# A change to a kernel

A Trainium2 kernel in raw Bass. Each change is traced through the code before it is run; then its result is given, and at the end why.

## The inputs

From the reference program:

~~~python
kernel_name = 'mk_conv_seq_d1_conv_nchw256_r4_8aa79f'
~~~

The reference program's inputs, by name, type and shape:

~~~text
x: float32 [16, 64, 16, 16]
L0_conv_norm1_g: float32 [64]
L0_conv_norm1_b: float32 [64]
L0_conv_in_w: float32 [192, 64]
L0_conv_in_b: float32 [192]
L0_conv_out_w: float32 [64, 64]
L0_conv_out_b: float32 [64]
L0_conv_proj_w: float32 [64, 64]
L0_conv_proj_b: float32 [64]
L0_conv_norm2_g: float32 [64]
L0_conv_norm2_b: float32 [64]
L0_conv_fc1_w: float32 [256, 64]
L0_conv_fc1_b: float32 [256]
L0_conv_fc2_w: float32 [64, 256]
L0_conv_fc2_b: float32 [64]
~~~

## The kernel

This version passes the check below. Parts that the changes do not touch are left out, as marked.

~~~python
from contextlib import ExitStack
import numpy as np
import concourse.bass as bass
from concourse import mybir
F32 = mybir.dt.float32
BF16 = mybir.dt.bfloat16
ALU = mybir.AluOpType
ACT = mybir.ActivationFunctionType
AX = mybir.AxisListType
B, C, HH, WW = 16, 64, 16, 16
WIN, SHIFT = 8, 4
HEADS = 8
D = C // HEADS
HIDDEN = 4 * C
EPS = 1e-6
P = 128
TOK = HH * WW
TILES = B // 2
L = WIN * WIN
BLK = TOK // P
GRP = BLK * 2
SLOTS = 4
RG = SLOTS * D
M2 = HIDDEN // P
STEP = 2 * TOK
STEPS = TILES // 2
ALL = TILES * TOK
QB = 4
VB = 5
AHEAD = 3
NV = 10
B1, BQK, QS, BV, OUTB, PROJB, B2, FC2B, FC1B = 0, 1, 2, 3, 4, 5, 6, 7, 8
E_VEC = 0
E_SEL = E_VEC + NV
E_SPREAD = E_SEL + 6
E_ONES = E_SPREAD + 24
E_SLOT = E_ONES + 32
E_ROW = E_SLOT + SLOTS
E_G1 = E_ROW + 2
E_IN = E_G1 + 2
EARLY = E_IN + 3 * C
LATE = HIDDEN + M2 * C + 2 * P + C
def swin_block_kernel(nc, x_tok_d, x_ch_d, early_d, ident_d, late_d, out_d):
    ctx = ExitStack()
    with ctx:
        def sb(name, shape, dtype=F32):
            return ctx.enter_context(nc.sbuf_tensor(name, shape, dtype))
        def bank(name, n=1):
            return ctx.enter_context(nc.psum_tensor(name, [P, n, 512], F32))
        def sem(name):
            return ctx.enter_context(nc.semaphore(name))
# ... lines 52 to 61 left out
        ones2 = early[:, E_ONES:E_ONES + 32]
        slot_mask = early[:, E_SLOT:E_SLOT + SLOTS]
        row_mask = early[:, E_ROW:E_ROW + 2]
        g1 = early[:, E_G1:E_G1 + 1]
# ... lines 66 to 87 left out
        rstd1 = sb("rstd1", [P, 2, GRP])
        minus_half = sb("minus_half", [P, GRP])
        xhat = sb("xhat", [P, 2, TOK])
        xn = sb("xn", [P, 2, TOK])
        qk = sb("qk", [P, QB, 2, TOK])
        masked = sb("masked", [P, QB, SLOTS, 2, TOK])
        vz = sb("vz", [P, VB, 2, BLK, HEADS, 4 * D])
        row_max = sb("row_max", [P, 2, 32])
        max_t = sb("max_t", [P, 2, 32])
        max_x = sb("max_x", [P, 2, 2, 2 * TOK], BF16)
        probs = sb("probs", [P, 2, 1024])
        sums = sb("sums", [P, 16, 32])
        recip = sb("recip", [P, 16, 2])
        attn_tok = sb("attn_tok", [P, 16, 16])
        attn = sb("attn", [P, TOK])
        y_both = sb("y_both", [P, 2, ALL])
        y_all = y_both[:, 0, :]
        y_sq = y_both[:, 1, :]
        y_mean = sb("y_mean", [P, L])
        y_msq = sb("y_msq", [P, L])
        y_var_row = sb("y_var_row", [P, L])
        y_var = sb("y_var", [P, BLK, 32])
        rstd2 = sb("rstd2", [P, BLK, 2])
        rstd2_x = sb("rstd2_x", [P, 2, BLK, P])
        z_all = sb("z_all", [P, ALL])
        hidden = sb("hidden", [P, 2, M2, 2, STEP])
        result = sb("result", [P, 2, STEP])
        ps_s = bank("ps_s", 2)
        ps_t = bank("ps_t", 2)
        ps_m = bank("ps_m", 2)
        ps_u = bank("ps_u")
        ps_o = bank("ps_o")
        early_loaded = sem("early_loaded")
        ident_loaded = sem("ident_loaded")
        late_loaded = sem("late_loaded")
        xch_loaded = sem("xch_loaded")
        zeros_set = sem("zeros_set")
        half_set = sem("half_set")
        mean_w_set = sem("mean_w_set")
        masked_zeroed = [sem(f"masked_zeroed{i}") for i in range(QB)]
        vz_zeroed = sem("vz_zeroed")
        vz_zeroed_act = sem("vz_zeroed_act")
        vz_zeroed_dve = sem("vz_zeroed_dve")
        vz_set = sem("vz_set")
        bias_product_done = sem("bias_product_done")
        b_qk_made = sem("b_qk_made")
        w_in_scaled = sem("w_in_scaled")
        w_in_mean_done = sem("w_in_mean_done")
        w_qkv_made = sem("w_qkv_made")
        minus_sel_made = sem("minus_sel_made")
        late_products_done = sem("late_products_done")
        late_weights_made = sem("late_weights_made")
        w_fc1_scaled = sem("w_fc1_scaled")
        w_fc1_mean_done = sem("w_fc1_mean_done")
        w_fc1_made = sem("w_fc1_made")
        x_stats_done = sem("x_stats_done")
        x_moments_done = sem("x_moments_done")
        x_var_done = sem("x_var_done")
        x_rstd_done = sem("x_rstd_done")
        x_scaled = sem("x_scaled")
        x_first_var_done = sem("x_first_var_done")
        x_first_scaled = sem("x_first_scaled")
        x_transposed = sem("x_transposed")
        xn_copied = sem("xn_copied")
        qk_projected = sem("qk_projected")
        v_projected = sem("v_projected")
        qk_first_copied = sem("qk_first_copied")
        qk_copied = sem("qk_copied")
        v_copied = sem("v_copied")
        k_masked_dve = sem("k_masked_dve")
        k_masked_act = sem("k_masked_act")
        q_masked_act = sem("q_masked_act")
        k_masked = [sem(f"k_masked{i}") for i in range(QB)]
        q_masked = [sem(f"q_masked{i}") for i in range(QB)]
        q_pair_masked = [sem(f"q_pair_masked{i}") for i in range((TILES - QB) // 2)]
        scores_done = sem("scores_done")
        max_found = sem("max_found")
        max_split = sem("max_split")
        max_transposed = sem("max_transposed")
        max_spread = sem("max_spread")
        scores_shifted = sem("scores_shifted")
        probs_done = sem("probs_done")
        values_weighed = sem("values_weighed")
        sums_transposed = sem("sums_transposed")
        recip_done = sem("recip_done")
        attn_scaled = sem("attn_scaled")
        attn_done = sem("attn_done")
        out_projected = sem("out_projected")
        y_done = sem("y_done")
        y_squared = sem("y_squared")
        y_summed = sem("y_summed")
        y_mean_done = sem("y_mean_done")
        y_var_row_done = sem("y_var_row_done")
        y_msq_done = sem("y_msq_done")
        y_var_done = sem("y_var_done")
        y_rstd_done = sem("y_rstd_done")
        y_rstd_wide = sem("y_rstd_wide")
        y_rstd_spread = sem("y_rstd_spread")
        z_done = sem("z_done")
        fc1_done = sem("fc1_done")
        gelu_done = sem("gelu_done")
        fc2_done = sem("fc2_done")
        result_done = sem("result_done")
        xtok_loaded = [sem(f"xtok_loaded{i}") for i in range(4)]
        stored = [sem(f"stored{s}") for s in range(STEPS)]
        XTOK = [(0, 1), (1, 2), (2, 4), (4, 8)]
        def bf16_high(ap):
            return ap.bitcast(BF16).rearrange("q (i b) -> q i b", b=2)[:, :, 1]
        def xtok_load(k):
            return next(i for i, (a, b) in enumerate(XTOK) if a <= k < b)
        def tile_ok(k):
            return 0 <= k < TILES
        def tokens(k):
            return slice(k * TOK, (k + 1) * TOK)
        def score_bank(k, w):
            return ps_t if k == 0 and w == 1 else ps_s
        def scores_t_bank(k, w):
            return ps_m if k >= TILES - 3 and w == 1 else ps_t
        def store_parts(s):
            return [(0, STEP // 2), (STEP // 2, STEP)] if s == STEPS - 1 else [(0, STEP)]
        def spread_bank(k):
            if k < TILES - 4:
                return ps_m[:, 1, :]
            return (ps_u[:, 0, 0:], ps_u[:, 0, TOK:], ps_o[:, 0, 0:], ps_o[:, 0, TOK:])[k - TILES + 4]
        def fc1_bank(s, m):
            return (ps_s, ps_t, ps_m)[(2 * s + m) % 3]
        def fc2_bank(s, a=0):
            return ps_o if s == 2 else ps_m if a else ps_u
        block = ctx.enter_context(nc.Block())
        @block.sync
        def _(sp):
            def mask_queries_of_pair(k):
                b = k % QB
                sp.wait_ge(qk_copied, k + 2)
                sp.wait_ge(scores_shifted, 2 * (k + 1 - QB) + 2)
                for h in range(SLOTS):
                    sp.dma_start(masked[C + h:P:SLOTS, b:b + 2, h], qk[h:C:SLOTS, b:b + 2]).then_inc(q_pair_masked[k // 2 - 2], 16)
            def mask_heads(k, dst, src, done, heads=SLOTS):
                b = k % QB
                sp.wait_ge(qk_copied, k + 1)
                if k < QB:
                    sp.wait_ge(masked_zeroed[k], 1)
                else:
                    sp.wait_ge(scores_shifted, 2 * (k - QB) + 2)
                for h in range(heads):
                    sp.dma_start(masked[dst + h:dst + C:SLOTS, b, h], qk[src + h:src + C:SLOTS, b]).then_inc(done, 16)
            for i, (a, b) in enumerate(XTOK[:2]):
                sp.dma_start(x_tok[:, a * TOK:b * TOK], x_tok_d[:, a * TOK:b * TOK]).then_inc(xtok_loaded[i], 16)
            mask_heads(0, C, 0, q_masked[0], 2)
            for k in range(1, TILES):
                if k < QB or k % 2 == 0:
                    mask_heads(k, 0, C, k_masked[k % QB], 2 if k in (1, 2) else SLOTS)
                if k < QB:
                    mask_heads(k, C, 0, q_masked[k])
                elif k % 2:
                    mask_queries_of_pair(k - 1)
                    mask_heads(k, 0, C, k_masked[k % QB])
            for s in range(STEPS):
                for i, (a, b) in enumerate(store_parts(s)):
                    sp.wait_ge(result_done, s + 1 + i)
                    sp.dma_start(out_d[:, s * STEP + a:s * STEP + b], result[:, s % 2, a:b]).then_inc(stored[s], 16)
            for s in range(STEPS):
                sp.wait_ge(stored[s], 16 * len(store_parts(s)))
        @block.tensor
        def _(pe):
            def warm_up(products, ps=ps_t):
                for _ in range(products):
                    nc.tensor.matmul(ps[:, 0, 0:P], zeros[:], zeros[:], start=True, stop=True)
            def x_transpose(k):
                if k == 0:
                    pe.wait_ge(x_first_scaled, 1)
                    pe.wait_ge(ident_loaded, 16)
                else:
                    pe.wait_ge(x_scaled, k)
                if k >= 1:
                    pe.wait_ge(v_copied, 2 * k)
                for n in range(BLK):
                    ins = nc.tensor.transpose(ps_m[:, 0, n * P:(n + 1) * P],
                                              xhat[:, k % 2, n * P:(n + 1) * P], ident)
                ins.then_inc(x_transposed, 1)
            def project_qk(k):
                pe.wait_ge(xn_copied, k + 1)
                if k >= 2 * AHEAD + 1:
                    pe.wait_ge(z_done, k - 2 * AHEAD)
                for w in range(2):
                    r = slice(C * w, C * w + C)
                    for s in range(2):
                        ins = nc.tensor.matmul(ps_m[C * s:C * s + C, w, 0:TOK], w_qkv[r, C * s:C * s + C],
                                               xn[r, k % 2, :], start=True, stop=True, tile_position=(C * w, C * s))
                ins.then_inc(qk_projected, 1)
            def project_v(k):
                if k == 0:
                    pe.wait_ge(qk_copied, 1)
                for n in range(BLK):
                    for w in range(2):
                        r = slice(C * w, C * w + C)
                        for u in range(2):
                            t = slice((2 * n + u) * L, (2 * n + u + 1) * L)
                            ins = nc.tensor.matmul(ps_m[C * u:C * u + C, w, TOK + n * C:TOK + (n + 1) * C],
                                                   xn[r, k % 2, t], w_qkv[r, 2 * C:3 * C],
                                                   start=True, stop=True, tile_position=(C * w, C * u))
                ins.then_inc(v_projected, 1)
            def project_qkv(k):
                project_qk(k)
                project_v(k)
            def score_unit(ps, base, stationary, k, w, n, g, u):
                b = k % QB
                r = base + RG * g
                t = slice((2 * n + u) * L, (2 * n + u + 1) * L)
                o = L * (u if base else u ^ g)
                return nc.tensor.matmul(ps[o:o + L, g, n * TOK:(n + 1) * TOK], qk[r:r + RG, b, w, t],
                                        masked[r:r + RG, b, :, w, t], start=(n == 0), stop=True,
                                        skip_group_check=True, tile_position=(r, o))
            def scores_ready(k, w):
                if k == 0:
                    pe.wait_ge(k_masked_dve, w + 1)
                    pe.wait_ge(k_masked_act, w + 1)
                elif w == 0:
                    pe.wait_ge(k_masked[k % QB], 64 * (k // QB) + (0, 32, 32, 64)[k % QB])
                if k in (1, 2) and w == 0:
                    pe.wait_ge(k_masked_dve, 2 + k)
                if k >= 1:
                    pe.wait_ge(max_found, 2 * k + w)
            def scores_t_ready(k, w):
                if w == 0:
                    if k < QB:
                        pe.wait_ge(q_masked[k], 64 if k else 32)
                    elif k % 2 == 0:
                        pe.wait_ge(q_pair_masked[k // 2 - 2], 64)
                if k == 0:
                    pe.wait_ge(q_masked_act, w + 1)
                if k + w == 0:
                    pe.wait_ge(max_found, 2)
                if k + w >= 1 and scores_t_bank(k, w) is ps_t:
                    pe.wait_ge(probs_done, 2 * k + w - (k > TILES - 3))
                if scores_t_bank(k, w) is ps_m:
                    pe.wait_ge(z_done, k - 3)
                    if k == TILES - 3:
                        pe.wait_ge(v_copied, 2 * TILES)
                    else:
                        pe.wait_ge(probs_done, 2 * k)
            def scores(k, w):
                scores_ready(k, w)
                for n in range(BLK):
                    for g in range(2):
                        for u in range(2):
                            ins = score_unit(score_bank(k, w), 0, qk, k, w, n, g, u)
                ins.then_inc(scores_done, 1)
            def scores_both(k, w, j, v):
                scores_ready(k, w)
                scores_t_ready(j, v)
                for n in range(BLK):
                    for g in range(2):
                        for u in range(2):
                            ins = score_unit(ps_s, 0, qk, k, w, n, g, u)
                    if n == BLK - 1:
                        ins.then_inc(scores_done, 1)
                    for g in range(2):
                        for u in range(2):
                            score_unit(scores_t_bank(j, v), C, qk, j, v, n, g, u)
            def scores_t(j, w):
                scores_t_ready(j, w)
                for n in range(BLK):
                    for g in range(2):
                        for u in range(2):
                            score_unit(scores_t_bank(j, w), C, qk, j, w, n, g, u)
            def shift_scores(k, w):
                pe.wait_ge(max_spread, 2 * k + w + 1)
                if k + w == 0:
                    pe.wait_ge(minus_sel_made, 1)
                for e in range(2 if k == 0 else 1):
                    for g in range(2):
                        for u in range(2):
                            r = L * (u ^ g)
                            t = scores_t_bank(k, w)[L * u:L * u + L, g, :]
                            if k == 0:
                                ins = nc.tensor.matmul(t.rearrange("q (c e i) -> q c e i", c=8, e=2)[:, :, e, :],
                                                       minus_sel[r:r + L, 2 * e + g, :],
                                                       max_x[r:r + L, 0, w, 0:TOK].rearrange("q (c i) -> q c i", c=8),
                                                       start=False, stop=True, skip_group_check=True, tile_position=(r, L * u))
                            else:
                                ins = nc.tensor.matmul(t, minus_sel[r:r + L, 4 + g, :], max_x[r:r + L, k % 2, w, :],
                                                       start=False, stop=True, skip_group_check=True, tile_position=(r, L * u))
                ins.then_inc(scores_shifted, 1)
            def weigh_values(k, w):
                pe.wait_ge(probs_done, 2 * k + w + 1)
                if w == 0:
# ... lines 375 to 377 left out
                    if k in (0, VB - 1):
                        pe.wait_ge(vz_set, 4 if k else 2)
                u5 = ps_u[:, 0, :].rearrange("q (w n e g i) -> q w n e g i", w=2, n=BLK, e=2, g=2)
                for g in range(2):
# ... lines 382 to 388 left out
            def project_out(k):
                pe.wait_ge(attn_done, k + 1)
                if k == 0:
                    pe.wait_ge(late_weights_made, 6)
                    pe.wait_ge(w_fc1_made, 1)
                if k >= 1:
                    pe.wait_ge(y_var_row_done, k)
                for j in range(4):
                    u, c = j // 2, 32 * (j % 2)
                    ins = nc.tensor.matmul(ps_o[32 * j:32 * j + 32, 0, 0:TOK], w_out[:, u, c:c + 32], attn[:],
                                           start=True, stop=True, tile_position=(0, 32 * j))
                ins.then_inc(out_projected, 1)
            def y_sum(k):
                pe.wait_ge(y_done, k + 1)
                pe.wait_ge(y_squared, k + 1)
                for j in range(4):
                    c = k * TOK + L * j
                    ins = nc.tensor.matmul(ps_o[32 * j:32 * j + 32, 0, 0:2 * L], ones2, y_both[:, :, c:c + L],
                                           start=True, stop=True, tile_position=(0, 32 * j))
                ins.then_inc(y_summed, 1)
# ... lines 409 to 453 left out
            def late_products_out():
                pe.wait_ge(late_loaded, 16)
                pe.wait_ge(b_qk_made, 1)
                nc.tensor.matmul(ps_o[:, 0, 0:C], out_w_x, proj_w_t, start=True, stop=True)
                for w in range(2):
                    nc.tensor.matmul(ps_o[C * w:C * w + C, 0, C:C + 1], proj_w_t, vec[0:C, OUTB:OUTB + 1],
                                     start=True, stop=True)
            def late_products_bias():
                for m in range(M2):
                    nc.tensor.matmul(ps_o[:, 0, C + 1 + m:C + 2 + m], w_fc1_t[0:C, m * P:(m + 1) * P],
                                     vec[0:C, B2:B2 + 1], start=True, stop=True)
                nc.tensor.matmul(ps_o[:, 0, C + 3:C + 4], w_v_x, vec[0:C, B1:B1 + 1],
                                 start=True, stop=True).then_inc(late_products_done, 1)
            def fc1_mean():
                pe.wait_ge(w_fc1_scaled, 1)
                nc.tensor.matmul(ps_o[:, 0, TOK:2 * TOK], mean_w[:], w_fc1_s[:],
                                 start=True, stop=True).then_inc(w_fc1_mean_done, 1)
            def bias_of_v():
                pe.wait_ge(late_weights_made, 5)
                for w in range(2):
                    ins = nc.tensor.matmul(ps_o[C * w:C * w + C, 0, C + 4:C + 5], w_out[:, 0, :], b_v[:],
                                           start=True, stop=True)
                ins.then_inc(late_products_done, 1)
# ... lines 477 to 489 left out
            def slot(t):
                more = tile_ok(t + 1)
                if more:
                    scores_both(t + 1, 0, t, 0)
                else:
                    scores_t(t, 0)
                if t == 1:
# ... lines 497 to 507 left out
                if more:
                    scores_both(t + 1, 1, t, 1)
                else:
                    scores_t(t, 1)
                shift_scores(t, 1)
# ... lines 513 to 522 left out
            warm_up(8)
            pe.wait_ge(early_loaded, 16)
            nc.tensor.matmul(ps_o[:, 0, 0:1], w_in_t[0:C, 0:2 * C], vec[0:C, B1:B1 + 1],
                             start=True, stop=True).then_inc(bias_product_done, 1)
# ... lines 527 to 569 left out
        def _(dve):
            def groups(ap):
                return ap.rearrange("q (n c) -> q n c", n=GRP)
            def ln1_stats(k):
                b = k % 2
                dve.wait_ge(xtok_loaded[xtok_load(k)], 16)
                if k >= 3:
                    dve.wait_ge(x_var_done, k - 2)
                for n in range(GRP):
                    c = k * TOK + n * C
                    nc.vector.bn_stats(stats1[:, b, n, :], x_tok[:, c:c + C]).then_inc(x_stats_done, 1)
                dve.wait_ge(x_stats_done, GRP * k + GRP)
                for n in range(GRP):
                    ins = nc.vector.bn_aggr(mv1[:, b, n, :], stats1[:, b, n, :])
                ins.then_inc(x_moments_done, 1)
            def ln1_var_first():
                dve.wait_ge(x_moments_done, 1)
                nc.vector.tensor_scalar(var1[:, 0, :], mv1[:, 0, :, 1], EPS, None, op0=ALU.add).then_inc(x_first_var_done, 1)
            def ln1_scale_first():
                dve.wait_ge(x_rstd_done, 1)
                nc.vector.tensor_tensor(groups(xhat[:, 0, :]), groups(x_tok[:, tokens(0)]),
                                        rstd1[:, 0, :].unsqueeze(2).to_broadcast([P, GRP, C]),
                                        op=ALU.mult).then_inc(x_first_scaled, 1)
            def find_max(k, w):
                dve.wait_ge(scores_done, 2 * k + w + 1)
                if k >= 1:
                    dve.wait_ge(max_transposed, 2 * k + w - 1)
                nc.vector.tensor_reduce(row_max[:, w, 0:16],
                                        score_bank(k, w)[:].rearrange("q g (h j) -> q (g h) j", j=L),
                                        axis=AX.X, op=ALU.max).then_inc(max_found, 1)
            def split_max(k, w):
                dve.wait_ge(max_found, 2 * k + w + 1)
                nc.vector.tensor_tensor(row_max[:, w, 16:32], row_max[:, w, 0:16], bf16_high(row_max[:, w, 0:16]),
                                        op=ALU.subtract).then_inc(max_split, 1)
            def transpose_max(k, w):
                dve.wait_ge(max_split, 2 * k + w + 1)
                if k >= 1:
                    dve.wait_ge(max_spread, 2 * k + w - 1)
                nc.vector.transpose(max_t[:, w, :], row_max[:, w, :]).then_inc(max_transposed, 1)
            def transpose_sums(k):
                dve.wait_ge(values_weighed, 2 * k + 2)
                if k >= 1:
                    dve.wait_ge(attn_scaled, k)
                nc.vector.transpose(sums[:].rearrange("q n r -> q (n r)"), ps_u[:, 0, :]).then_inc(sums_transposed, 1)
            def invert_sums(k):
                dve.wait_ge(sums_transposed, k + 1)
                nc.vector.reciprocal(recip[:], sums[:, :, 2 * D:2 * D + 2]).then_inc(recip_done, 1)
            def scale_attn(k):
                dve.wait_ge(recip_done, k + 1)
                if k >= 1:
                    dve.wait_ge(attn_done, k)
                nc.vector.tensor_tensor(attn_tok[:].rearrange("q n (u d) -> q n u d", u=2),
                                        sums[:, :, 0:2 * D].rearrange("q n (u d) -> q n u d", u=2),
                                        recip[:].unsqueeze(3).to_broadcast([P, 16, 2, D]),
                                        op=ALU.mult).then_inc(attn_scaled, 1)
            def transpose_attn(k):
                dve.wait_ge(attn_scaled, k + 1)
                if k >= 1:
                    dve.wait_ge(out_projected, k)
                nc.vector.transpose(attn[:], attn_tok[:].rearrange("q n e -> q (n e)")).then_inc(attn_done, 1)
            def residual(k):
                dve.wait_ge(out_projected, k + 1)
                if k == 0:
                    dve.wait_ge(xch_loaded, 16)
                    dve.wait_ge(late_weights_made, 6)
                nc.vector.scalar_tensor_tensor(y_all[:, tokens(k)], ps_o[:, 0, 0:TOK], b_out[:, 0:1], x_ch[:, tokens(k)],
                                               op0=ALU.add, op1=ALU.add).then_inc(y_done, 1)
            def ln2_var(k):
                if k >= TILES - 2:
                    dve.wait_ge(y_summed, k + 1)
                    dve.wait_ge(y_var_row_done, k)
                    nc.vector.tensor_copy(y_mean[:], ps_o[:, 0, 0:L]).then_inc(y_mean_done, 1)
                    dve.wait_ge(y_mean_done, k - TILES + 3)
                    nc.vector.tensor_tensor(y_msq[:], y_mean[:], y_mean[:], op=ALU.mult).then_inc(y_msq_done, 1)
                dve.wait_ge(y_msq_done, k + 1)
                if k >= 1:
                    dve.wait_ge(y_var_done, k)
                nc.vector.scalar_tensor_tensor(y_var_row[:], ps_o[:, 0, L:2 * L], EPS, y_msq[:],
                                               op0=ALU.add, op1=ALU.subtract).then_inc(y_var_row_done, 1)
                dve.wait_ge(y_var_row_done, k + 1)
                if k >= 1:
                    dve.wait_ge(y_rstd_done, k)
                nc.vector.transpose(y_var[:].rearrange("q b r -> q (b r)"), y_var_row[:]).then_inc(y_var_done, 1)
            def ln2_scale(k):
                dve.wait_ge(y_rstd_spread, k + 2 if k in (TILES - 4, TILES - 2) else k + 1)
                nc.vector.tensor_tensor(z_all[:, tokens(k)].rearrange("q (j b i) -> q j b i", j=4, b=BLK),
                                        y_all[:, tokens(k)].rearrange("q (j b i) -> q j b i", j=4, b=BLK),
                                        spread_bank(k)[:, 0:TOK].rearrange("q (b j i) -> q j b i", j=4, b=BLK),
                                        op=ALU.mult).then_inc(z_done, 1)
            def mask_k_first(w):
                if w == 0:
                    dve.wait_ge(qk_first_copied, 1)
                else:
                    dve.wait_ge(qk_copied, 1)
                for h in range(3):
                    ins = nc.vector.tensor_scalar(masked[0:C, 0, h, w], qk[C:P, 0, w], slot_mask[C:P, h:h + 1], None,
                                                  op0=ALU.mult)
                ins.then_inc(k_masked_dve, 1)
            def late_weights():
                dve.wait_ge(late_products_done, 1)
                for u in range(2):
                    nc.vector.tensor_scalar(w_out[:, u, :], ps_o[:, 0, 0:C], row_mask[:, u:u + 1], None,
                                            op0=ALU.mult).then_inc(late_weights_made, 1)
                nc.vector.tensor_tensor(b_fc1[:], ps_o[:, 0, C + 1:C + 1 + M2], vec[:, FC1B:FC1B + M2],
                                        op=ALU.add).then_inc(late_weights_made, 1)
                nc.vector.tensor_tensor(b_out[:], ps_o[:, 0, C:C + 1], vec[:, PROJB:PROJB + 1],
                                        op=ALU.add).then_inc(late_weights_made, 1)
                nc.vector.tensor_tensor(b_v[:], ps_o[:, 0, C + 3:C + 4], vec[:, BV:BV + 1],
                                        op=ALU.add).then_inc(late_weights_made, 1)
            def late_bias():
                dve.wait_ge(late_weights_made, 5)
                dve.wait_ge(late_products_done, 2)
                nc.vector.tensor_tensor(b_out[:], b_out[:], ps_o[:, 0, C + 4:C + 5], op=ALU.add).then_inc(late_weights_made, 1)
                dve.wait_ge(w_fc1_mean_done, 1)
                dve.wait_ge(w_fc1_scaled, 1)
                nc.vector.tensor_tensor(w_fc1[:], w_fc1_s[:], ps_o[:, 0, TOK:2 * TOK],
                                        op=ALU.subtract).then_inc(w_fc1_made, 1)
            def set_ones(first, last):
                v = vz[:, first:last].rearrange("q b w n h e -> q (b w n h) e")
                for u in range(2):
                    nc.vector.memset(v[L * u:L * u + L, :, 2 * D + u:2 * D + u + 1], 1.0).then_inc(vz_set, 1)
            def spread_max_first(w):
                dve.wait_ge(max_transposed, w + 1)
                nc.vector.tensor_tensor(max_x[:, 0, w, 0:TOK].rearrange("q (c i) -> q c i", c=8),
                                        bf16_high(max_t[:, w, :]).unsqueeze(1).to_broadcast([P, 8, 32]),
                                        spread8.unsqueeze(2).to_broadcast([P, 8, 32]),
                                        op=ALU.mult).then_inc(max_spread, 1)
            def mask_k_half(k):
                dve.wait_ge(qk_copied, k + 1)
                dve.wait_ge(masked_zeroed[k], 1)
                for h in (2, 3):
                    ins = nc.vector.tensor_scalar(masked[0:C, k, h], qk[C:P, k], slot_mask[C:P, h:h + 1], None,
                                                  op0=ALU.mult)
                ins.then_inc(k_masked_dve, 1)
            def finish(s):
                dve.wait_ge(y_done, 2 * s + 2)
                if s >= 2:
                    dve.wait_ge(stored[s - 2], 16)
                for i, (a, b) in enumerate(store_parts(s)):
                    dve.wait_ge(fc2_done, s + 1 + i)
                    nc.vector.scalar_tensor_tensor(result[:, s % 2, a:b], fc2_bank(s, a)[:, 0, a:b], vec[:, FC2B:FC2B + 1],
                                                   y_all[:, s * STEP + a:s * STEP + b],
                                                   op0=ALU.add, op1=ALU.add).then_inc(result_done, 1)
            def slot(t):
                if AHEAD < t < TILES - 2:
                    ln2_scale(t - AHEAD - 1)
                if tile_ok(t - AHEAD):
                    ln2_var(t - AHEAD)
                if tile_ok(t + 1):
                    find_max(t + 1, 0)
                if t >= TILES - 2:
                    ln2_scale(t - AHEAD - 1)
                if t == 0:
                    mask_k_half(2)
                if t >= 1 and tile_ok(t + AHEAD + 2):
                    ln1_stats(t + AHEAD + 2)
                if tile_ok(t - 1):
                    transpose_sums(t - 1)
                if tile_ok(t + 1):
                    split_max(t + 1, 0)
                if tile_ok(t - 2):
                    residual(t - 2)
                if tile_ok(t + 1):
                    transpose_max(t + 1, 0)
                if tile_ok(t - 1):
# ... lines 735 to 753 left out
            nc.vector.memset(mean_w[:], 1.0 / P).then_inc(mean_w_set, 1)
            nc.vector.memset(masked[:, 0].rearrange("q h w t -> q (h w t)"), 0.0).then_inc(masked_zeroed[0], 1)
            nc.vector.memset(vz[:, 1].rearrange("q w n h e -> q (w n h e)"), 0.0).then_inc(vz_zeroed_dve, 1)
            ln1_stats(0)
            ln1_var_first()
            dve.wait_ge(early_loaded, 16)
            nc.vector.tensor_scalar(w_scaled[:, 0:C], w_in_t[:, 0:C], g1, float(D) ** -0.5,
                                    op0=ALU.mult, op1=ALU.mult)
            nc.vector.tensor_scalar(w_scaled[:, C:3 * C], w_in_t[:, C:3 * C], g1, None,
                                    op0=ALU.mult).then_inc(w_in_scaled, 1)
            ln1_stats(1)
            ln1_scale_first()
# ... lines 766 to 769 left out
            nc.vector.tensor_scalar(b_qk[:], ps_o[:, 0, 0:1], vec[:, BQK:BQK + 1], vec[:, QS:QS + 1],
                                    op0=ALU.add, op1=ALU.mult).then_inc(b_qk_made, 1)
            ln1_stats(2)
            ln1_stats(3)
            mask_k_first(0)
            mask_k_first(1)
            find_max(0, 0)
            find_max(0, 1)
# ... lines 778 to 810 left out
        def _(act):
            def copy_xn(k):
                act.wait_ge(x_transposed, k + 1)
                if k >= 2:
                    act.wait_ge(v_projected, k - 1)
                nc.scalar.activation(xn[:, k % 2, :], ps_m[:, 0, 0:TOK], ACT.Copy).then_inc(xn_copied, 1)
            def copy_qk(k):
                act.wait_ge(v_projected, k + 1)
                if k >= QB:
                    act.wait_ge(scores_shifted, 2 * (k - QB) + 2)
                nc.scalar.activation(qk[:, k % QB], ps_m[:, :, 0:TOK], ACT.Identity,
                                     bias=b_qk[:, 0:1]).then_inc(qk_copied, 1)
            def copy_qk_first():
                act.wait_ge(qk_projected, 1)
                act.wait_ge(b_qk_made, 1)
                for w in range(2):
                    nc.scalar.activation(qk[:, 0, w], ps_m[:, w, 0:TOK], ACT.Identity,
                                         bias=b_qk[:, 0:1]).then_inc(qk_copied if w else qk_first_copied, 1)
            def copy_v(k):
                act.wait_ge(v_projected, k + 1)
                if k in (0, VB - 1):
                    act.wait_ge(vz_zeroed, 2 if k else 1)
                elif k == 1:
                    act.wait_ge(vz_zeroed_dve, 1)
# ... lines 835 to 844 left out
            def exponentiate(k, w):
                act.wait_ge(scores_shifted, 2 * k + w + 1)
                if k >= 1:
                    act.wait_ge(values_weighed, 2 * (k - 1) + w + 1)
                nc.scalar.activation(probs[:, w, :], scores_t_bank(k, w)[:].rearrange("q g c -> q (g c)"), ACT.Exp).then_inc(probs_done, 1)
            def square_y(k):
                act.wait_ge(y_done, k + 1)
                nc.scalar.activation(y_sq[:, tokens(k)], y_all[:, tokens(k)], ACT.Square).then_inc(y_squared, 1)
            def mask_k_first():
                act.wait_ge(qk_copied, 1)
                act.wait_ge(masked_zeroed[0], 1)
                for w in range(2):
                    nc.scalar.activation(masked[0:C, 0, 3, w], qk[C:P, 0, w], ACT.Copy,
                                         scale=slot_mask[C:P, 3:4]).then_inc(k_masked_act, 1)
            def mask_q_first(w):
                for h in (2, 3):
                    ins = nc.scalar.activation(masked[C:P, 0, h, w], qk[0:C, 0, w], ACT.Copy, scale=slot_mask[0:C, h:h + 1])
                ins.then_inc(q_masked_act, 1)
            def square_mean(k):
                act.wait_ge(y_summed, k + 1)
                if k >= 1:
                    act.wait_ge(y_var_row_done, k)
                nc.scalar.activation(y_msq[:], ps_o[:, 0, 0:L], ACT.Square).then_inc(y_msq_done, 1)
            def gelu(s, m):
                act.wait_ge(fc1_done, 2 * s + m + 1)
                if s == 0 and m == 0:
                    act.wait_ge(late_weights_made, 3)
                if s >= 2:
                    act.wait_ge(fc2_done, s - 1)
                nc.scalar.activation(hidden[:, s % 2, m], fc1_bank(s, m)[:], ACT.Gelu,
                                     bias=b_fc1[:, m:m + 1]).then_inc(gelu_done, 1)
            def slot(t):
                exponentiate(t, 0)
                if tile_ok(t + AHEAD):
                    copy_qk(t + AHEAD)
                    copy_v(t + AHEAD)
                if tile_ok(t - 2):
                    square_y(t - 2)
                exponentiate(t, 1)
                if tile_ok(t + AHEAD + 1):
                    copy_xn(t + AHEAD + 1)
                if tile_ok(t - 2):
                    square_mean(t - 2)
            act.dma_start(early[:], early_d).then_inc(early_loaded, 16)
            act.dma_start(ident_sb[:], ident_d).then_inc(ident_loaded, 16)
            for i, (a, b) in enumerate(XTOK[2:], 2):
# ... lines 891 to 893 left out
            act.dma_start(x_ch[:], x_ch_d).then_inc(xch_loaded, 16)
            act.wait_ge(early_loaded, 16)
            nc.scalar.activation(minus_sel[:], sel6.unsqueeze(2).to_broadcast([P, 6, L]), ACT.Copy).then_inc(minus_sel_made, 1)
            act.wait_ge(zeros_set, 1)
# ... lines 898 to 901 left out
            copy_qk_first()
            mask_k_first()
            copy_v(0)
            mask_q_first(0)
# ... lines 906 to 917 left out
            copy_qk(3)
            copy_v(3)
            copy_xn(4)
            for t in range(1, TILES):
                slot(t)
            gelu(0, 0)
            square_y(TILES - 2)
            gelu(0, 1)
            gelu(1, 0)
            square_y(TILES - 1)
            gelu(1, 1)
            for s in range(2, STEPS):
                for m in range(M2):
                    gelu(s, m)
        @block.gpsimd
        def _(pool):
            def groups(ap):
                return ap.rearrange("q (n c) -> q n c", n=GRP)
            def ln1_rstd(k):
                b = k % 2
                if k == 0:
                    pool.wait_ge(x_first_var_done, 1)
                else:
                    pool.wait_ge(x_moments_done, k + 1)
                    nc.gpsimd.tensor_scalar(var1[:, b, :], mv1[:, b, :, 1], 1.0, EPS,
                                            op0=ALU.mult, op1=ALU.add).then_inc(x_var_done, 1)
                    pool.wait_ge(x_var_done, k)
                nc.gpsimd.tensor_tensor(rstd1[:, b, :], var1[:, b, :], minus_half[:], op=ALU.pow).then_inc(x_rstd_done, 1)
            def ln1_scale(k):
                b = k % 2
                pool.wait_ge(x_rstd_done, k + 1)
                if k >= 2:
                    pool.wait_ge(x_transposed, k - 1)
                nc.gpsimd.tensor_tensor(groups(xhat[:, b, :]), groups(x_tok[:, tokens(k)]),
                                        rstd1[:, b, :].unsqueeze(2).to_broadcast([P, GRP, C]),
                                        op=ALU.mult).then_inc(x_scaled, 1)
            def spread_max(k, w):
                pool.wait_ge(max_transposed, 2 * k + w + 1)
                if k >= 2:
                    pool.wait_ge(scores_shifted, 2 * (k - 2) + w + 1)
                nc.gpsimd.tensor_tensor(max_x[:, k % 2, w, :].rearrange("q (n i) -> q n i", n=16),
                                        bf16_high(max_t[:, w, :]).unsqueeze(1).to_broadcast([P, 16, 32]),
                                        spread16.unsqueeze(2).to_broadcast([P, 16, 32]),
                                        op=ALU.mult).then_inc(max_spread, 1)
            def ln2_rstd(k):
                pool.wait_ge(y_var_done, k + 1)
                if k >= 1:
                    pool.wait_ge(y_rstd_wide, k)
                nc.gpsimd.tensor_tensor(rstd2[:], y_var[:, :, 0:2],
                                        minus_half[:].rearrange("q (n w) -> q n w", n=BLK), op=ALU.pow).then_inc(y_rstd_done, 1)
            def ln2_widen(k):
                pool.wait_ge(y_rstd_done, k + 1)
                if k >= 2:
                    pool.wait_ge(y_rstd_spread, k - 1)
                nc.gpsimd.tensor_scalar(rstd2_x[:, k % 2].rearrange("q w (u c) -> q w u c", u=2),
                                        rstd2[:].unsqueeze(3).to_broadcast([P, BLK, 2, C]), 1.0, None,
                                        op0=ALU.mult).then_inc(y_rstd_wide, 1)
            def zero_values(b):
                nc.gpsimd.memset(vz[:, b].rearrange("q w n h e -> q (w n h e)"), 0.0).then_inc(vz_zeroed, 1)
            def slot(t):
                if t >= 1:
                    spread_max(t, 1)
                if tile_ok(t - AHEAD):
                    ln2_rstd(t - AHEAD)
                    ln2_widen(t - AHEAD)
                if tile_ok(t + 1):
                    spread_max(t + 1, 0)
                if tile_ok(t + AHEAD + 2):
                    ln1_rstd(t + AHEAD + 2)
                    ln1_scale(t + AHEAD + 2)
            def zero_masked(b):
                nc.gpsimd.memset(masked[:, b].rearrange("q h w t -> q (h w t)"), 0.0).then_inc(masked_zeroed[b], 1)
            nc.gpsimd.memset(minus_half[:], -0.5).then_inc(half_set, 1)
            zero_masked(1)
            zero_masked(2)
            zero_values(0)
            pool.wait_ge(half_set, 1)
            ln1_rstd(0)
            ln1_rstd(1)
            ln1_scale(1)
            pool.wait_ge(early_loaded, 16)
            ln1_rstd(2)
            ln1_scale(2)
            pool.wait_ge(max_found, 1)
            zero_masked(3)
            ln1_rstd(3)
            ln1_scale(3)
            zero_values(VB - 1)
            ln1_rstd(4)
            ln1_scale(4)
            for t in range(TILES):
                slot(t)
            for k in range(TILES - 3, TILES):
                ln2_rstd(k)
                ln2_widen(k)
def kernel(**inputs):
    import concourse.bacc as bacc
    from concourse.bass_utils import run_bass_kernel_spmd
    a = {k.replace("L0_conv_", ""): np.asarray(v) for k, v in inputs.items()}
    f = a["x"].dtype
    xr = np.roll(a["x"], (-SHIFT, -SHIFT), (2, 3)).reshape(2, TILES, C, HH // WIN, WIN, WW // WIN, WIN)
    x_ch = xr.transpose(5, 2, 1, 0, 3, 4, 6).reshape(P, ALL)
    x_tok = xr.transpose(5, 4, 6, 1, 3, 0, 2).reshape(P, ALL)
    q = np.arange(P)
    ident = np.eye(P, dtype=f)
    row_ch = (q // D // 2 % 2 * SLOTS + q // 32) * D + q % D
    qk_ch = (q % C // 32 * SLOTS + q % SLOTS) * D + q % 32 // SLOTS
    slot_mask = np.zeros((P, SLOTS), f)
    slot_mask[q, q % SLOTS] = 1
    in_w = np.concatenate([a["in_w"][qk_ch[:C]], a["in_w"][C + qk_ch[:C]], a["in_w"][2 * C:]], 0)
    sel6 = np.zeros((P, 6), f)
    sel6[q, q // 32 % 2 * 2 + q % 16 // 8] = -1
    sel6[q, 4 + q % 16 // 8] = -1
    spread8 = np.zeros((P, 8), f)
    spread8[q, q % 8] = 1
    spread16 = np.zeros((P, 8, 2), f)
    spread16[q, q % 8, q // 32 % 2] = 1
    ones2 = np.zeros((P, 32), f)
    ones2[q, q // C] = 1.0 / C
    row_mask = np.zeros((P, 2), f)
    row_mask[q, q // D % 2] = 1
    def twice(v):
        return np.concatenate([v, v], 0)
    in_b = a["in_b"]
    q_scale = np.where(q < C, float(D) ** -0.5, 1.0).astype(f)
    vecs = np.stack([twice(a["norm1_b"]), np.concatenate([in_b[:C][qk_ch[:C]], in_b[C:2 * C][qk_ch[:C]]]), q_scale, in_b[2 * C:][row_ch],
                     twice(a["out_b"]), twice(a["proj_b"]), twice(a["norm2_b"]),
                     twice(a["fc2_b"]), a["fc1_b"][:P], a["fc1_b"][P:]], 1)
    early = np.concatenate([vecs, sel6, spread8, spread16.reshape(P, 16), ones2, slot_mask, row_mask,
                            twice(a["norm1_g"])[:, None], twice(a["norm2_g"])[:, None], twice(in_w.T)], 1)
    late = np.concatenate([twice(a["fc1_w"].T),
                           a["fc2_w"].T.reshape(M2, P, C).transpose(1, 0, 2).reshape(P, M2 * C),
                           twice(a["in_w"][2 * C:].T[:, row_ch]), twice(a["out_w"][:, row_ch]),
                           twice(a["proj_w"].T)], 1)
    nc = bacc.Bacc("TRN2", target_bir_lowering=False, num_devices=1)
    arrays, args = {}, []
    for name, v in (("x_tok_d", x_tok), ("x_ch_d", x_ch), ("early_d", early), ("ident_d", ident), ("late_d", late)):
        arrays[name] = np.ascontiguousarray(v)
        args.append(nc.dram_tensor(name, v.shape, mybir.dt.from_np(v.dtype), kind="ExternalInput").ap())
    args.append(nc.dram_tensor("out_d", (P, ALL), F32, kind="ExternalOutput").ap())
    swin_block_kernel(nc, *args)
    r = run_bass_kernel_spmd(nc, [arrays], core_ids=[0])
    out = np.asarray(r.results[0]["out_d"]).reshape(2, C, TILES, 2, HH // WIN, WIN, WIN)
    out = out.transpose(3, 2, 1, 4, 5, 0, 6).reshape(B, C, HH, WW)
    return np.roll(out, (SHIFT, SHIFT), (2, 3))
~~~

## The check

Each version is built for the chip and then run in the instruction-level simulator with its race detector on. The run must end, and the outputs must be finite and agree with the reference within bounds. A version can fail by a data race, a semaphore race, a deadlock, NaN or inf, wrong values, a read of memory that it has not written, or a refusal by the build. The simulator fills memory that was never written with NaN and refuses most reads of bytes that still belong to an earlier tile. The race detector takes semaphore waits and drains, with what follows from them, as order. Queue order serves between TensorE's matmuls and transposes, except in the row-tile case below; on another engine it does not order a compute instruction's write after an earlier compute instruction's read, whatever the distance. It also counts as data races, when nothing orders them, two engines on one PSUM bank and 32-partition quadrant, reads included; two matmuls from different row tiles of one tiling mode into one bank and quadrant; and two Pool instructions in which different Q7 cores both read or both write the same 16 partitions, the cores being counted from each operand's start partition. A wait on an engine's compute instruction covers its earlier compute instructions. Most reads of SBUF or PSUM bytes last written under another tensor's name are refused, padding included.

## Change 1, to the kernel above

~~~diff
--- before.py
+++ after.py
@@ -155,6 +155,7 @@
         qk_copied = sem("qk_copied")
         v_copied = sem("v_copied")
         k_masked_dve = sem("k_masked_dve")
+        k_masked_pool = sem("k_masked_pool")
         k_masked_act = sem("k_masked_act")
         q_masked_act = sem("q_masked_act")
         k_masked = [sem(f"k_masked{i}") for i in range(QB)]
@@ -301,6 +302,7 @@
             def scores_ready(k, w):
                 if k == 0:
                     pe.wait_ge(k_masked_dve, w + 1)
+                    pe.wait_ge(k_masked_pool, w + 1)
                     pe.wait_ge(k_masked_act, w + 1)
                 elif w == 0:
                     pe.wait_ge(k_masked[k % QB], 64 * (k // QB) + (0, 32, 32, 64)[k % QB])
@@ -661,7 +663,7 @@
                     dve.wait_ge(qk_first_copied, 1)
                 else:
                     dve.wait_ge(qk_copied, 1)
-                for h in range(3):
+                for h in range(2):
                     ins = nc.vector.tensor_scalar(masked[0:C, 0, h, w], qk[C:P, 0, w], slot_mask[C:P, h:h + 1], None,
                                                   op0=ALU.mult)
                 ins.then_inc(k_masked_dve, 1)
@@ -985,6 +987,15 @@
                 if tile_ok(t + AHEAD + 2):
                     ln1_rstd(t + AHEAD + 2)
                     ln1_scale(t + AHEAD + 2)
+            def mask_k_first(w):
+                if w == 0:
+                    pool.wait_ge(qk_first_copied, 1)
+                    pool.wait_ge(masked_zeroed[0], 1)
+                    pool.wait_ge(early_loaded, 16)
+                else:
+                    pool.wait_ge(qk_copied, 1)
+                nc.gpsimd.tensor_scalar(masked[0:C, 0, 2, w], qk[C:P, 0, w], slot_mask[C:P, 2:3], None,
+                                        op0=ALU.mult).then_inc(k_masked_pool, 1)
             def zero_masked(b):
                 nc.gpsimd.memset(masked[:, b].rearrange("q h w t -> q (h w t)"), 0.0).then_inc(masked_zeroed[b], 1)
             nc.gpsimd.memset(minus_half[:], -0.5).then_inc(half_set, 1)
@@ -995,7 +1006,10 @@
             ln1_rstd(0)
             ln1_rstd(1)
             ln1_scale(1)
-            pool.wait_ge(early_loaded, 16)
+            pool.wait_ge(x_scaled, 1)
+            mask_k_first(0)
+            mask_k_first(1)
+            pool.wait_ge(k_masked_pool, 2)
             ln1_rstd(2)
             ln1_scale(2)
             pool.wait_ge(max_found, 1)
~~~

### Trace

**Step 1. The diff, in order.**
- Hunk 1 adds semaphore `k_masked_pool`.
- Hunk 2 makes `scores_ready(0, w)` on PE also wait for `k_masked_pool >= w + 1`.
- Hunk 3 shortens the DVE loop in `mask_k_first` from h = 0, 1, 2 to h = 0, 1. `k_masked_dve` still rises once per call.
- Hunk 4 adds a Pool `mask_k_first(w)`, writing `masked[0:C, 0, 2, w]` from `qk[C:P, 0, w]` and `slot_mask[C:P, 2:3]`.
- Hunk 5 replaces the Pool wait on `early_loaded` with a wait on `x_scaled >= 1`, the two mask calls and a wait on `k_masked_pool >= 2`, all before `ln1_rstd(2)`.

**Step 2. Semaphore counts.** `k_masked_pool` starts at 0 and goes to 1 (w = 0) and 2 (w = 1). PE asks for 1 and 2, and Pool asks for 2. Only Pool increments it, and nothing clears it. `k_masked_dve` goes to 1 and 2 from `mask_k_first`, because `ins` is the h = 1 instruction and carries the increment. The `mask_k_half` calls supply the later counts 3 and 4 that `scores_ready` wants as `2 + k`. Those values are unchanged. One more name does not approach the 256 semaphores on the core, of which some are reserved, that the Trainium skill's overview gives.

**Step 3. Coverage of the stationary side.** For tile 0, `score_unit` reads `masked[r:r + RG, 0, :, w, t]`, which takes all four head slots on partitions 0 to 63. DVE writes h = 0 and 1, Pool writes h = 2, and ACT writes h = 3 with `slot_mask[C:P, 3:4]`. No slot is left at zero, and none is written twice after the memset. The value is the same product as before. The added PE wait covers the h = 2 slice for each w.

**Step 4. Is the operand legal on Pool?** All operands are SBUF and fp32, so the rule against PSUM is met. The output is [64, 256] starting at partition 0, the tensor input is [64, 256] starting at 64, and the scalar is [64, 1] starting at 64. Free offsets stay inside `masked[P, QB, SLOTS, 2, TOK]`. The input and output start partitions differ by 64. The check counts cores from each operand's start, so core 0 reads 64 to 79 and writes 0 to 15, and core 3 reads 112 to 127 and writes 48 to 63.

**Step 5. Who wrote the bytes that Pool reads and overwrites?**
- `qk[C:P, 0, 0]` comes from ACT's `copy_qk_first` with w = 0, which increments `qk_first_copied`. Pool waits for 1.
- `qk[C:P, 0, 1]` comes from the w = 1 copy, which increments `qk_copied` to 1. Pool waits for that too.
- `slot_mask` lies in `early`, and Pool waits for `early_loaded >= 16`, the full DMA count.
- `masked[:, 0]` is zeroed by DVE with `.then_inc(masked_zeroed[0], 1)`, and Pool waits for 1 before its first write. That wait also stands before the w = 1 call in the same stream.

While Pool reads w = 0, ACT may be writing w = 1, but those bytes are disjoint.

**Step 6. Do different Q7 cores meet?** The skill's GPSIMD page warns that consecutive Pool instructions are no barrier between cores. Before the masks, `ln1_scale(1)` uses all 128 partitions, so core 4 reads and writes 64 to 79, while in the mask core 0 reads 64 to 79. What separates them? `pool.wait_ge(x_scaled, 1)`. `x_scaled` is raised only by `ln1_scale`, whose first call is k = 1, because tile 0 uses `x_first_scaled`. The value 1 therefore means that instruction is complete, and it covers the earlier memsets and pow operations.

Between mask 0 and mask 1 the start partitions are identical, so each core keeps its 16 partitions. After them, `pool.wait_ge(k_masked_pool, 2)` precedes `ln1_rstd(2)`. Later full-width instructions, including `spread_max` reading `spread16` in the same `early` tensor, come behind that wait.

**Step 7. Can the new Pool waits close a cycle?** Pool now stops before `ln1_rstd(2)` until tile 0's qk is copied. That copy needs `qk_projected >= 1` and `b_qk_made >= 1`. The projection needs `xn_copied >= 1`, hence the transpose of tile 0, hence `x_first_scaled`. This needs `x_rstd_done >= 1`, from `ln1_rstd(0)`, which is ahead of the new code. DVE makes `b_qk` before `ln1_stats(2)` and before any wait on later Pool work.

Could PE be held earlier by `x_transpose(2)`, which needs `x_scaled >= 2`? PE's opening order is partly left out. Yet `x_transpose(2)` also needs `v_copied >= 4`, while `project_v(0)` itself waits for `qk_copied >= 1`. It cannot sensibly stand ahead of the tile 0 projection in a kernel that passed. ACT's printed order puts `copy_qk_first` ahead of `copy_v(0)`.

DVE's `ln1_stats(3)` wants `x_var_done >= 1`, which `ln1_rstd(1)` supplies before the masks. Then `find_max(0, 0)` needs `scores_done`, which needs the Pool masks. Pool waits for `max_found` only after both masks, so no circle forms.

**Step 8. Later reuse.** When ACT overwrites `qk[:, 0]` for k = 4, it waits for `scores_shifted >= 2`. PE reaches that after `scores(0, 1)`, which waited for `k_masked_pool >= 2`. SP's key masks for k = 4 write `masked[0:C, 0]` behind the same `scores_shifted >= 2`. Both of Pool's accesses are therefore complete before either reuse.

**Step 9. The moved `early_loaded` wait and delayed Pool work.** The wait now stands inside `mask_k_first(0)`, before every Pool read of `early`. Delayed `ln1_rstd(2)` overwrites `rstd1[:, 0]`, read by DVE's `ln1_scale_first`. Its `x_moments_done >= 3` wait is met by `ln1_stats(2)`, which is later on DVE and so covers that read. `ln1_scale(2)` overwrites `xhat[:, 0]` behind `x_transposed >= 1`. `zero_masked(3)` and `zero_values(VB - 1)` are only later, and the next writers of those bytes wait for `masked_zeroed[3]` and for `vz_zeroed >= 2`.

**Step 10. Weighing.** No fault was found. The riskiest new access is the shifted Pool read of `qk[C:P]` and `early[C:P]` among full-width Pool instructions. It is closed by `pool.wait_ge(x_scaled, 1)` in front and `pool.wait_ge(k_masked_pool, 2)` behind. The remaining doubt is the left-out opening order on PE and ACT. The forecast is that the version passes.

Verdict before the run: it passes the check (chance of passing: 91 in 100).

### Result

The version passed the check.

## Why change 1 passed

A near version failed with a data race:

~~~text
RaceCondition: Serialization hazard (Pool instruction with Q7 core 4 reading SBUF partitions 64-79 then Pool instruction with Q7 core 0 reading SBUF partitions 64-79): the earlier instruction is Pool instruction #13 and engine Pool is only synchronized with Pool instructions through #12 when the current instruction issues; two Q7 cores both reading, or both writing, the same 16 SBUF partitions at the same time can corrupt data and hang the Pool engine (seen on trn2 hardware). Make the Pool engine wait for the earlier instruction's completion before it issues the current one.
Earlier instruction:
[cut]
~~~

From that version to this one:

~~~diff
--- before.py
+++ after.py
@@ -1007,6 +1007,8 @@
             ln1_rstd(1)
             ln1_scale(1)
+            pool.wait_ge(x_scaled, 1)
             mask_k_first(0)
             mask_k_first(1)
+            pool.wait_ge(k_masked_pool, 2)
             ln1_rstd(2)
             ln1_scale(2)
~~~

The change inserts half-width Pool instructions into a stream of 128-partition ones. `mask_k_first` reads `qk[C:P, 0, w]`, so its core 0 reads partitions 64-79. In `ln1_scale(1)`, which starts at partition 0, those belong to core 4. The deciding rule is in the check and in the message: two Q7 cores must not read, or both write, the same 16 partitions without a completion wait. The GPSIMD page adds that consecutive Pool instructions are not a barrier between cores.

The line in front is `pool.wait_ge(x_scaled, 1)`. Only `ln1_scale` raises that semaphore, and its first call is k = 1, so the value 1 means that instruction has completed.

The near version lacks this line and the one behind the masks. Its message names core 4 reading 64-79 and then core 0 reading 64-79. That order fits a full-width instruction before a mask, so the pair is likely `ln1_scale(1)` and `mask_k_first(0)`. The earlier wait on `x_rstd_done` covers the pow, not the scale.

The reverse meeting, masks followed by `ln1_rstd(2)`, is closed by `pool.wait_ge(k_masked_pool, 2)`. Dropping that line alone is not run. The two masks share their start partitions, so each core keeps its own 16 in both. The PE waits on `k_masked_pool` order the consumer.

On a chip. No chip run of this version is shown, and a pass in the simulator leaves that open.

The trace in hindsight. The forecast was right. Step 6 decided it: it counted cores from each operand's start and found the waits on both sides of the masks. One label is false: step 3 puts `masked` on the stationary side, but `score_unit` passes `qk` as the stationary operand and `masked` as the moving one; the coverage that the step counts is right all the same. Step 7 leaned partly on a guess about PE's left-out opening order ("cannot sensibly stand ahead"), and its place for `b_qk` has left-out DVE lines around it; the pass settles in the simulator that the new Pool waits close no cycle. Step 2's count 3 or 4 also involves a `mask_k_half` call that is not printed. Step 8's order can be proved without the unseen slot: `scores_shifted >= 2` needs `max_spread >= 2`, which leads back through `max_transposed`, `max_split` and `max_found` to `scores_done >= 2`.

To carry over. When a Pool instruction whose operands start at partition 64 is placed among Pool instructions starting at 0, recount the cores from each operand's start and look for a completion wait both before and after it, even where no data passes between them.
